# A change to a kernel

A Trainium2 kernel in raw Bass. Each change is traced through the code before it is run; then its result is given, and at the end why.

## The kernel

This version passes the check below. Parts that the changes do not touch are left out, as marked.

~~~python
from contextlib import ExitStack
import concourse.bass as bass
from concourse import mybir
P = 128
G = 4
HEADS = 4
NEG_SLOPE = 0.2
EPS = 1e-5
BIG = 3e38
FAR = 1e30
RING = 4
class Count:
# ... lines 13 to 26 left out
def gnn_kernel(nc, x, src, dst, e128, e32, lin_W, att_src, att_dst, lin_edge_W, att_edge, bias,
# ... lines 28 to 34 left out
    NT = G * GROUPS
# ... lines 36 to 38 left out
    assert GROUPS % 2 == 0 and D == 2 * P and KE * G == P and e128.shape[1] == P
# ... lines 40 to 46 left out
    assert len(M0) == 4 and R0 <= 32 and R0 % 2 == 0
    assert M1[-1][1] < C1
# ... lines 49 to 52 left out
    assert SW - TC >= T0
# ... lines 54 to 82 left out
    def need(eng, sem, n):
        if not (isinstance(n, int) and n <= 0):
            eng.wait_ge(sem, n)
    def early(g, n):
        return isinstance(g, int) and g < n
    def late(g, n):
        return isinstance(g, int) and g + n >= GROUPS
# ... lines 90 to 97 left out
    with top:
        def alloc(stack, name, shape, dt=f32):
            return stack.enter_context(nc.sbuf_tensor(name, shape, dt))
        def sem(name):
            return top.enter_context(nc.semaphore(name))
# ... lines 103 to 107 left out
        B = [top.enter_context(nc.psum_tensor(f"bank{i}", [P, 512], f32)) for i in range(8)]
        ident = alloc(top, "ident", [P, P])
        identh = alloc(top, "identh", [P, P], f16)
        ones = alloc(top, "ones", [P, P])
        upto = alloc(top, "upto", [P, P])
        after = alloc(top, "after", [P, P])
# ... lines 114 to 128 left out
        ph = ExitStack()
        with ph:
# ... lines 131 to 141 left out
            with nc.Block() as block:
                @block.gpsimd
                def _(pool):
                    c = Count(pool, s_const)
                    c.did(nc.gpsimd.memset(ident[:], 0.0))
                    c.did(nc.gpsimd.memset(ones[:], 1.0))
# ... lines 148 to 151 left out
                    c.did(nc.gpsimd.affine_select(out=ident[:], in_=ident[:], compare_op=ALU.not_equal,
# ... lines 153 to 159 left out
                    c.did(nc.gpsimd.tensor_copy(identh[:], ident[:]))
# ... lines 161 to 197 left out
                def _(dve):
# ... lines 199 to 223 left out
                    for k in range(2):
                        c.did(nc.vector.tensor_copy(wst[:, k, 0:D], B[k][:, 0:D]))
                    dve.wait_ge(s_mm, 2)
                    for k in range(2):
                        c.did(nc.vector.tensor_copy(wst[:, k, D:XW], B[2 + k][:, 0:8]))
                    c.wait()
                    for r in range(4):
                        c.did(nc.vector.tensor_copy(wedge[r * KE:(r + 1) * KE, r * HEADS:(r + 1) * HEADS],
                                                    B[4][r * KE:(r + 1) * KE, 0:HEADS]))
                @block.tensor
                def _(pe):
                    pe.wait_ge(s_const, 8)
                    pe.wait_ge(s_attl, 16 * (3 * HEADS + 27))
                    for k in range(2):
                        for c in range(2):
                            t = nc.tensor.transpose(B[k][:, c * P:(c + 1) * P], lw[:, c, k * P:(k + 1) * P], ident[:])
                    t.then_inc(s_mm, 1)
                    for k in range(2):
                        for c in range(2):
                            nc.tensor.matmul(B[2 + k][:, 0:8], lw[:, c, k * P:(k + 1) * P], ab[:, c, 0:8],
                                             start=(c == 0), stop=(c == 1))
                    for c in range(2):
                        t = nc.tensor.matmul(B[4][:, 0:HEADS], le4[:, c, :, :].rearrange("p r k -> p (r k)"),
# ... lines 247 to 252 left out
        with srt:
# ... lines 254 to 268 left out
            XB = B[6]
            XR, XQ = divmod(N - (UNITS - 1) * U * P, P)
            X_LAST = (XR > 0) + (XQ > 0)
            assert 0 < XR * P + XQ <= U * P
# ... lines 273 to 291 left out
            def turn_x(pe, u, s, k, last):
                pe.wait_ge(x_loaded[s], 16 * (k + 1) + 16 * (X_LAST - 1) * last)
                need(pe, xt_a, u)
                for j in range(U):
                    for h in range(2):
                        o = nc.tensor.transpose(XB[:, (h * U + j) * P:(h * U + j + 1) * P], xin[s][:, j, h * P:(h + 1) * P],
                                                ident[:])
# ... lines 299 to 322 left out
            with ph:
# ... lines 324 to 336 left out
                HB, OB, KB, EB, AB = B[1], B[2:6], B[2:4], B[7], B[0]
# ... lines 338 to 340 left out
                with nc.Block() as block:
# ... lines 342 to 365 left out
                    def _(pe):
                        def turn_e(g, s, i, last):
                            pe.wait_ge(e_ld[s], 16 * (i + 1) + 16 * last)
                            need(pe, h_ea, 2 * g - 1)
                            nc.tensor.transpose(EB[:, 0:P], ein[s][:, :, :].rearrange("p t k -> p (t k)"), ident[:])\
# ... lines 371 to 374 left out
                        def body(g, s, i, last):
# ... lines 376 to 382 left out
                            if not late(g, 1):
# ... lines 384 to 387 left out
                            if not late(g, 1):
                                turn_e(g + 1, 1 - s, i1, late(g, 2))
                        pe.wait_ge(h_rows, 2)
                        for q in range(2):
                            for c in range(NC):
                                o = nc.tensor.transpose(KB[q][:, c * P:(c + 1) * P], krf[q][:, c, :], ident[:])
# ... lines 394 to 398 left out
                        nc.tensor.matmul(OB[0][:, 0:NT], ones[:], hist[:], start=True, stop=True)
                        nc.tensor.matmul(OB[2][:, 0:NT], after[:], hist[:], start=True, stop=True).then_inc(h_psum, 1)
                    @block.vector
                    def _(dve):
                        c = Count(dve, h_chain)
                        dve.wait_ge(h_loaded, KEYS)
                        for q in range(2):
                            nc.vector.tensor_copy(krf[q][:], kr[q][:]).then_inc(h_rows, 1)
                        dve.wait_ge(h_psum, 1)
                        for q in range(2):
                            c.did(nc.vector.tensor_copy(KF[q][:], KB[q][:, 0:NT]))
                            c.did(nc.vector.tensor_copy(KI[:, q, 0:NT], KB[q][:, 0:NT]))
                        c.wait()
                        for q in range(2):
                            c.did(nc.vector.tensor_scalar(ki[q][:], KI[:, q, 0:NT], P - 1, None, ALU.bitwise_and))
                            c.did(nc.vector.tensor_scalar(ki[2 + q][:], KI[:, q, 0:NT], 7, None, ALU.arith_shift_right))
                        c.wait()
                        for q in range(2):
                            c.did(nc.vector.tensor_copy(LO[q][:], ki[q][:]))
                            c.did(nc.vector.tensor_copy(HI[q][:], ki[2 + q][:]))
                        c.wait()
                        for j in range(G):
                            one_hots(0, 0, j, h_oh, (0,))
                        c.did(nc.vector.tensor_copy(PD[:, :, 0], KF[0][:]))
                        c.did(nc.vector.tensor_copy(PD[:, :, 1].bitcast(i32), KI[:, 1, 0:NT]))
                        c.did(nc.vector.memset(PD[:, :, 6:8], 0.0))
                        def body(g, s, i, last):
                            if not late(g, 1):
                                need(dve, h_acc, g)
                            for j in range(U):
                                if not late(g, 1):
                                    for k in range(2):
                                        one_hots(g + 1, 1 - s, 2 * j + k, h_oh, (0,))
                                evacuate_x(dve, g, s, i, j, OB[s * U + j])
                        groups(dve, body)
                        dve.wait_ge(h_acc, GROUPS)
                        nc.vector.tensor_copy(hist[:], HB[:, 0:NT]).then_inc(h_rows, 1)
                        dve.wait_ge(h_rows, 3)
                        dve.wait_ge(h_psum, 2)
                        c.step(nc.vector.tensor_copy(tot[0][:], OB[0][:, 0:NT]))
                        c.step(nc.vector.tensor_tensor_scan(cum[:], tot[0][:], tot[0][:], 0.0, ALU.add, ALU.max))
                        c.step(nc.vector.tensor_tensor(cum[:], cum[:], tot[0][:], ALU.subtract))
                        c.step(nc.vector.tensor_tensor(start[:], cum[:], OB[2][:, 0:NT], ALU.add))
                        c.step(nc.vector.tensor_scalar(tot[1][:], hist[:], 0.0, OOB, ALU.is_equal, ALU.mult))
                        c.did(nc.vector.tensor_tensor(heads[:], tot[1][:], start[:], ALU.add))
                        c.step(nc.vector.scalar_tensor_tensor(tot[0][:], start[:], -1.0 - NP, hist[:],
                                                              ALU.add, ALU.add))
                        c.step(nc.vector.scalar_tensor_tensor(tot[1][:], hist[:], 0.0, tot[0][:],
                                                              ALU.is_gt, ALU.mult))
                        c.did(nc.vector.tensor_scalar(lastd[:], tot[1][:], float(NP), None, ALU.add))
                    @block.scalar
                    def _(act):
                        def copy_e(g, s):
                            act.wait_ge(h_e, 2 * g + 1)
                            nc.scalar.copy(eT[s][:], EB[:, 0:P]).then_inc(h_ea, 1)
                        def keep_e(g):
                            act.wait_ge(h_e, 2 * g + 2)
                            nc.scalar.copy(PD[:, bass.ds(g * G, G), 2:6], AB[:, 0:G * HEADS].rearrange("p (t h) -> p t h", t=G))\
                                .then_inc(h_ea, 1)
                        def body(g, s, i, last):
                            if not late(g, 1):
                                copy_x(act, g + 1, 1 - s)
                            keep_e(g)
                            if not early(g, 1):
                                store_x(act, g - 1, 1 - s)
                            if not late(g, 1):
                                copy_e(g + 1, 1 - s)
                        copy_x(act, 0, 0)
                        copy_e(0, 0)
                        groups(act, body)
                        store_x(act, GROUPS - 1, 1)
            ph = ExitStack()
            with ph:
# ... lines 472 to 477 stand in the diff
                cnt = [alloc(ph, f"earlier{s}", [P, G]) for s in range(2)]
                rk = [alloc(ph, f"rank{s}", [P, G]) for s in range(2)]
                ri = [alloc(ph, f"rank_int{s}", [P, G], i32) for s in range(2)]
                kcol = [alloc(ph, f"key_col{s}", [P, G]) for s in range(2)]
                hx = [alloc(ph, f"r_head_rows{s}", [P, G], i32) for s in range(2)]
                pd = [alloc(ph, f"by_dst{s}", [P, G, 8]) for s in range(2)]
                sn = [alloc(ph, f"r_s_dst{s}", [P, G, HEADS]) for s in range(2)]
                ds_st = sems("r_ds_stored")
                r_init, r_oh, r_kc, r_tk, r_upd = sem("r_init"), sem("r_oh"), sem("r_key_col"), sem("r_tk"), sem("r_upd")
                r_ott, r_look, r_ot, r_tab, r_eq, r_rank = (sem("r_ott"), sem("r_look"), sem("r_ot"), sem("r_tab"),
                                                            sem("r_eq"), sem("r_rank"))
                r_pay, r_ch = sem("r_pay"), sem("r_chain")
                with nc.Block() as block:
                    @block.sync
                    def _(sp):
                        def body(g, s, i, last):
                            load_x(sp, GROUPS + g, s, last)
                        groups(sp, body)
                    @block.gpsimd
                    def _(pool):
                        def body(g, s, i, last):
                            pool.wait_ge(r_pay, g + 1)
                            pool.sem_inc(turn, 1)
                            for j in range(G):
                                pool.indirect_dma_start(
                                    out=DS, out_offset=bass.IndirectOffsetOnAxis(ap=ri[s][:, j:j + 1], axis=0),
                                    in_=pd[s][:, j, :], in_offset=None).then_inc(ds_st[s], 16)
                                pool.indirect_dma_start(
                                    out=DS, out_offset=bass.IndirectOffsetOnAxis(ap=hx[s][:, j:j + 1], axis=0),
                                    element_offset=8, in_=sn[s][:, j, :], in_offset=None,
                                    bounds_check=NP - 1, oob_is_err=False).then_inc(ds_st[s], 16)
                        groups(pool, body)
                        for s in range(2):
                            pool.wait_ge(ds_st[s], 16 * 2 * G * PAIRS)
                    @block.scalar
                    def _(act):
                        def body(g, s, i, last):
                            if isinstance(g, int) and g == 0:
                                act.wait_ge(r_init, 1)
                            need(act, r_upd, g)
                            need(act, r_look, G * (g - 1))
                            nc.scalar.copy(tab[s][:], B[0][:, 0:NT]).then_inc(r_tab, 1)
                            act.wait_ge(r_ott, g + 1)
                            nc.scalar.copy(oT[s][:], OT).then_inc(r_ot, 1)
                            if not early(g, 1):
                                store_x(act, GROUPS + g - 1, 1 - s)
                            if not late(g, 1):
                                copy_x(act, GROUPS + g + 1, 1 - s)
                        copy_x(act, GROUPS, 0)
                        groups(act, body)
                        store_x(act, UNITS - 1, 1)
                        for s in range(2):
                            act.wait_ge(xp_stored[s], 16 * GROUPS)
                    @block.tensor
                    def _(pe):
                        nc.tensor.matmul(B[0][:, 0:NT], ident[:], start[:], start=True, stop=True).then_inc(r_init, 1)
                        def spread(g, s):
                            pe.wait_ge(r_kc, g + 1)
                            need(pe, r_eq, G * g)
                            for j in range(G):
                                o = nc.tensor.transpose(KB[:, j * P:(j + 1) * P], kcol[s][:, j:j + 1].to_broadcast([P, P]),
                                                        ident[:])
                            o.then_inc(r_tk, 1)
                        def body(g, s, i, last):
                            u = GROUPS + g
                            pe.wait_ge(r_oh, g + 1)
                            need(pe, r_ot, g)
                            for j in range(G):
                                o = nc.tensor.transpose(OT[:, j * P:(j + 1) * P], ohlo[0][s][:, j, :], identh[:])
                            o.then_inc(r_ott, 1)
                            for j in range(G):
                                first = isinstance(g, int) and g == 0 and j == 0
                                nc.tensor.matmul(B[1][:, 0:NT], ohlo[1][s][:, j, :], ohhi[1][s][:, j, :],
                                                 start=first, stop=last and j == G - 1)
                            pe.wait_ge(r_tab, g + 1)
                            for j in range(G):
                                o = nc.tensor.matmul(B[0][:, 0:NT], ohlo[0][s][:, j, :], ohhi[0][s][:, j, :],
                                                     start=False, stop=True, skip_group_check=True)
                            o.then_inc(r_upd, 1)
                            project(pe, u, s, 0, XO, U * u)
                            pe.wait_ge(r_ot, g + 1)
                            for j in range(G):
# ... lines 560 to 565 stand in the diff
                                    turn_x(pe, u + 1, 1 - s, PAIRS + (i if s == 0 else i + 1), late(g, 2))
                            if not late(g, 1):
                                spread(g + 1, 1 - s)
                        turn_x(pe, GROUPS, 0, PAIRS, False)
                        spread(0, 0)
                        groups(pe, body)
                    @block.vector
                    def _(dve):
                        c = Count(dve, r_ch)
                        c.did(nc.vector.memset(prior[:, 0:(G - 1) * P], 1.0))
                        c.did(nc.vector.tensor_copy(prior[:, (G - 1) * P:G * P], upto[:]))
                        def keys(g, s):
                            need(dve, r_look, 4 * (g - 1))
                            nc.vector.tensor_copy(kcol[s][:], KF[0][:, bass.ds(g * G, G)]).then_inc(r_kc, 1)
                        def equal(g, s, j):
                            w = (j + 1) * P
                            nc.vector.scalar_tensor_tensor(eqj[j % 2][:, 0:w], KB[:, 0:w], kcol[s][:, j:j + 1],
                                                           prior[:, G * P - w:G * P], ALU.is_equal, ALU.mult,
                                                           accum_out=cnt[s][:, j:j + 1]).then_inc(r_eq, 1)
                        def find(g, s, j):
                            t = g * G + j
                            dve.wait_ge(r_look, t + 1)
                            dve.wait_ge(r_eq, t + 1)
                            nc.vector.tensor_tensor_reduce(
                                out=lkj[j % 2][:], in0=UB[j % 2][:, 0:NT], in1=ohhi[0][s][:, j, :], scale=1.0,
                                scalar=cnt[s][:, j:j + 1], op0=ALU.mult, op1=ALU.add,
                                accum_out=rk[s][:, j:j + 1]).then_inc(r_rank, 1)
                        keys(0, 0)
                        for j in range(G):
                            one_hots(0, 0, j, r_oh, (0, 1))
                        c.wait()
                        def body(g, s, i, last):
                            t4, u = bass.ds(g * G, G), GROUPS + g
                            if not late(g, 1):
                                keys(g + 1, 1 - s)
                            dve.wait_ge(r_tk, g + 1)
                            equal(g, s, 0)
                            for j in range(G):
                                if j < G - 1:
                                    equal(g, s, j + 1)
                                if not late(g, 1):
                                    one_hots(g + 1, 1 - s, j, r_oh, (0, 1))
                                find(g, s, j)
                                if j % 2 == 0:
                                    evacuate_x(dve, u, s, PAIRS + i, j // 2, XO)
                            need(dve, ds_st[s], 16 * 2 * G * i)
                            nc.vector.tensor_copy(pd[s][:], PD[:, t4, :])
                            nc.vector.tensor_copy(hx[s][:], heads[:, t4])
                            dve.wait_ge(sd_ok, U * (g + 1))
                            nc.vector.tensor_copy(sn[s][:], SD[:, t4, :])
                            dve.wait_ge(r_rank, 4 * (g + 1))
                            nc.vector.tensor_scalar(ri[s][:], rk[s][:], -1.0, None, ALU.add).then_inc(r_pay, 1)
                        groups(dve, body)
                        c.step(nc.vector.tensor_scalar(lkj[0][:], B[1][:, 0:NT], 1.0, None, ALU.max))
                        nc.vector.reciprocal(rcn[:], lkj[0][:])
        CH = pieces(NT, P)
# ... lines 622 to 627 stand in the diff
            sh = [alloc(ph, f"m_head_s{s}", [P, G, HEADS]) for s in range(2)]
            sr = [alloc(ph, f"m_src{r}", [P, G], i32) for r in range(RING)]
            xg = [alloc(ph, f"xg{r}", [P, G, MW]) for r in range(RING)]
            msg = [alloc(ph, f"msg{s}", [P, G, MW]) for s in range(2)]
            lg = [alloc(ph, f"m_logit{s}", [P, G, HEADS]) for s in range(2)]
            ks = [alloc(ph, f"m_key_scaled{s}", [P, G, HEADS]) for s in range(2)]
            TH = G * HEADS
            kt = [alloc(ph, f"m_turned_keys{s}", [TH, 2, P]) for s in range(2)]
            lk = [alloc(ph, f"m_turned{s}", [TH, P]) for s in range(2)]
            lr = alloc(ph, "m_leaky", [TH, P])
            rf = [alloc(ph, f"m_reset{s}", [TH, P + 1]) for s in range(2)]
            sd = [alloc(ph, f"m_s_dst{s}", [TH, P]) for s in range(2)]
            mf = alloc(ph, "m_max_f", [TH, P])
            mb = alloc(ph, "m_max_b", [TH, P])
            em = [alloc(ph, f"m_shifted{s}", [TH, 2, P]) for s in range(2)]
            sel = [alloc(ph, f"m_sel{s}", [P, G, P]) for s in range(2)]
            ct = [alloc(ph, f"ct{s}", [P, G, CW]) for s in range(2)]
            ds_ld, xg_ld, ct_st = sems("m_ds_loaded"), sems("m_x_gathered", RING), sems("m_ct_stored")
            m_src, m_ks, m_key, m_sel, m_log, m_lt = (sem("m_src"), sem("m_key_scaled"), sem("m_key"), sem("m_sel"),
                                                      sem("m_logit"), sem("m_logit_t"))
            m_em, m_eb, m_exp = sem("m_shifted"), sem("m_shifted_back"), sem("m_exp_and_max")
# ... lines 649 to 655 stand in the diff
                    sp.wait_ge(f_key, 1)
                    with nc.allow_non_contiguous_dma(reason="one word of each tile"):
                        for c, (a, n) in enumerate(CH):
                            sp.dma_start(fk[0:n, c:c + 1], DS[a * P:(a + n) * P, :].rearrange("(t p) w -> t p w", p=P)[:, 0, 0:1])\
                                .then_inc(f_ld, 16)
                        sp.wait_ge(f_s, 16 * len(CH))
                        for c, (a, n) in enumerate(CH):
                            sp.dma_start(DS[a * P:(a + n) * P, :].rearrange("(t p) w -> t p w", p=P)[:, 0, 8:8 + HEADS],
                                         fs[0:n, c, :]).then_inc(f_ld, 16)
                    sp.wait_ge(f_ld, 32 * len(CH))
                    def body(g, s, i, last):
                        need(sp, ds_ld[s], 16 * i)
                        sp.dma_start(ds[:, bass.ds(g * G, G), :], tiles(DS, g)[:, :, 0:12]).then_inc(ds_ld[s], 16)
                    groups(sp, body)
                @block.gpsimd
                def _(pool):
                    pool.wait_ge(f_key, 2)
                    for c, (a, n) in enumerate(CH):
                        pool.indirect_dma_start(
                            out=fs[0:n, c, :], out_offset=None, in_=XP, element_offset=D + HEADS,
                            in_offset=bass.IndirectOffsetOnAxis(ap=fi[0:n, c:c + 1], axis=0)).then_inc(f_s, 16)
                    def body(g, r, u):
                        pool.wait_ge(m_src, g + 1)
                        need(pool, m_msg, G * (g - RING + 1))
                        pool.sem_inc(turn, 1)
                        for j in range(G):
                            pool.indirect_dma_start(
                                out=xg[r][:, j, :], out_offset=None, in_=XP,
                                in_offset=bass.IndirectOffsetOnAxis(ap=sr[r][:, j:j + 1], axis=0))\
                                .then_inc(xg_ld[r], 16)
                    rings(pool, body)
# ... lines 687 to 692 stand in the diff
                    c.wait()
                    base0, STEPS = c.n, 5
                    dve.wait_ge(f_ld, 16 * len(CH))
                    nc.vector.tensor_copy(fi[:], fk[:]).then_inc(f_key, 1)
                    def sources(g, r, u):
                        dve.wait_ge(ds_ld[r % 2], 16 * (2 * u + r // 2 + 1))
                        nc.vector.tensor_copy(sr[r][:], ds[:, bass.ds(g * G, G), 1].bitcast(i32)).then_inc(m_src, 1)
                    def logits(g, r, u):
                        dve.wait_ge(xg_ld[r], 16 * G * (u + 1))
                        nc.vector.tensor_tensor(lg[r % 2][:], ds[:, bass.ds(g * G, G), 2:6], xg[r][:, :, D:MW], ALU.add)\
                            .then_inc(m_log, 1)
                    def fill(g, r):
                        s, k = r % 2, kt[r % 2]
                        dve.wait_ge(m_lk, 2 * g + 1)
                        c.at(base0 + g * STEPS)
                        c.step(nc.vector.tensor_tensor(rf[s][:, 1:P], k[:, 0, 0:P - 1], k[:, 0, 1:P], ALU.subtract))
                        nc.vector.tensor_tensor_scan(sd[s][:], rf[s][:, 0:P], k[:, 1, :], -BIG, ALU.add, ALU.max)\
                            .then_inc(m_em, 1)
                    def maxima(g, r):
                        e, b = em[r % 2], rf[r % 2]
                        dve.wait_ge(m_lk, 2 * g + 2)
                        c.at(base0 + g * STEPS)
                        c.n = 1
                        c.step(nc.vector.scalar_tensor_tensor(lr[:], lk[r % 2][:], NEG_SLOPE, lk[r % 2][:], ALU.mult, ALU.max))
                        c.did(nc.vector.tensor_tensor_scan(mf[:], b[:, 0:P], lr[:], -BIG, ALU.add, ALU.max))
                        c.did(nc.vector.tensor_tensor_scan(mb[:, ::-1], b[:, P:0:-1], lr[:, ::-1], -BIG, ALU.add, ALU.max))
                        c.wait()
                        c.step(nc.vector.tensor_tensor(e[:, 1, :], mf[:], mb[:], ALU.max))
                        assert c.n == STEPS
                        nc.vector.tensor_tensor(e[:, 0, :], lr[:], e[:, 1, :], ALU.subtract).then_inc(m_em, 1)
                    def select(g, r):
# ... lines 724 to 730 stand in the diff
                        dve.wait_ge(m_exp, 2 * g + 1)
                        for j in range(G):
                            nc.vector.tensor_tensor(m[:, j, 0:D].rearrange("p (h d) -> p h d", h=HEADS),
                                                    xg[r][:, j, 0:D].rearrange("p (h d) -> p h d", h=HEADS),
                                                    m[:, j, D:MW].unsqueeze(2).to_broadcast([P, HEADS, HD]),
                                                    ALU.mult).then_inc(m_msg, 1)
                    def body(g, r, u):
                        r1, r3 = (r + 1) % RING, (r + 3) % RING
                        if not late(g, 3):
                            sources(g + 3, r3, u + (r + 3) // RING)
                        if not late(g, 1):
                            logits(g + 1, r1, u + (r + 1) // RING)
                        message(g, r)
                        if not late(g, 1):
                            maxima(g + 1, r1)
                            select(g + 1, r1)
                        if not late(g, 2):
                            fill(g + 2, r)
                    for g in range(3):
                        sources(g, g, 0)
                    fill(0, 0)
                    logits(0, 0, 0)
                    maxima(0, 0)
                    select(0, 0)
                    fill(1, 1)
                    rings(dve, body)
                @block.tensor
# ... lines 758 to 766 stand in the diff
                        need(pe, m_lk, 2 * g)
                        nc.tensor.transpose(LT[0:TH, 0:P], ks[s][:].rearrange("p t h -> p (t h)"), ident[:])
                        nc.tensor.transpose(LT[0:TH, P:2 * P], sh[s][:].rearrange("p t h -> p (t h)"), ident[:])\
                            .then_inc(m_lt, 1)
                    def turned(g, s):
                        pe.wait_ge(m_log, g + 1)
                        pe.wait_ge(m_em, 2 * g + 1)
                        pe.wait_ge(m_lk, 2 * g + 1)
                        nc.tensor.matmul(LT[0:TH, 0:P], lg[s][:].rearrange("p t h -> p (t h)"), ident[:], start=True, stop=False)
                        nc.tensor.matmul(LT[0:TH, 0:P], ident[0:TH, 0:TH], sd[s][:], start=False, stop=True).then_inc(m_lt, 1)
                    def back(g, s):
                        pe.wait_ge(m_em, 2 * g + 2)
                        need(pe, m_exp, 2 * g)
                        pe.sem_inc(pturn, 1)
                        for k in range(2):
                            o = nc.tensor.transpose(EB[:, k * TH:(k + 1) * TH], em[s][:, k, :], ident[0:TH, 0:TH])
                        o.then_inc(m_eb, 1)
                    def sums(g, s):
                        pe.wait_ge(m_sel, g + 1)
                        for j in range(G):
                            pe.wait_ge(m_msg, G * g + j + 1)
                            need(pe, m_ct, G * (g - 1) + j + 1)
                            nc.tensor.matmul(SB[j][:, 0:MW], sel[s][:, j, :], msg[s][:, j, :], start=True, stop=True)\
                                .then_inc(m_sum, 1)
# ... lines 791 to 807 stand in the diff
                def _(act):
                    def scaled(g, s, i):
                        act.wait_ge(ds_ld[s], 16 * (i + 1))
                        need(act, m_sel, g - 1)
                        nc.scalar.copy(sh[s][:], ds[:, bass.ds(g * G, G), 8:8 + HEADS])
                        nc.scalar.mul(ks[s][:], ds[:, bass.ds(g * G, G), 0:1].to_broadcast([P, G, HEADS]), FAR).then_inc(m_ks, 1)
                    def turned_keys(g, s):
                        act.wait_ge(m_lt, 2 * g + 1)
                        need(act, m_em, 2 * g - 2)
                        nc.scalar.copy(kt[s][:].rearrange("p k n -> p (k n)"), LT[0:TH, 0:2 * P]).then_inc(m_lk, 1)
                    def turned(g, s):
                        act.wait_ge(m_lt, 2 * g + 2)
                        need(act, m_em, 2 * g - 2)
                        nc.scalar.copy(lk[s][:], LT[0:TH, 0:P]).then_inc(m_lk, 1)
                    def exponentials(g, s, i):
                        act.wait_ge(m_eb, g + 1)
                        need(act, m_sum, G * (g - 1))
                        nc.scalar.activation(msg[s][:, :, D:MW], EB[:, 0:TH].rearrange("p (t h) -> p t h", t=G), ACT.Exp)\
                            .then_inc(m_exp, 1)
                        need(act, ct_st[s], 16 * i)
                        nc.scalar.copy(ct[s][:, :, MW:CW], EB[:, TH:2 * TH].rearrange("p (t h) -> p t h", t=G)).then_inc(m_exp, 1)
                    def body(g, s, i, last):
                        if not late(g, 2):
                            scaled(g + 2, s, i + 1)
                        if not late(g, 1):
                            turned(g + 1, 1 - s)
                        for j in range(G):
                            act.wait_ge(m_sum, G * g + j + 1)
                            nc.scalar.copy(ct[s][:, j, 0:MW], SB[j][:, 0:MW]).then_inc(m_ct, 1)
                        if not late(g, 1):
                            exponentials(g + 1, 1 - s, i if s == 0 else i + 1)
                        if not late(g, 2):
                            turned_keys(g + 2, s)
                        act.wait_ge(m_ct, G * (g + 1))
                        act.wait_ge(m_exp, 2 * (g + 1))
                        act.dma_start(tiles(CT, g), ct[s][:]).then_inc(ct_st[s], 16)
                    scaled(0, 0, 0)
                    scaled(1, 1, 0)
                    turned_keys(0, 0)
                    turned(0, 0)
                    turned_keys(1, 1)
                    exponentials(0, 0, 0)
                    groups(act, body)
                    for s in range(2):
                        act.wait_ge(ct_st[s], 16 * PAIRS)
        ph = ExitStack()
        with ph:
            own = alloc(ph, "own", [P, NC, P, DW])
            tl = alloc(ph, "tails", [P, NC, CW])
            hd = alloc(ph, "heads", [P, NC, CW])
            eqj = alloc(ph, "z_eq", [P, NC, P])
            kk = alloc(ph, "z_ends", [P, NC, 2])
            cnt = alloc(ph, "z_count", [P, NC])
            posi = alloc(ph, "z_row0_int", [P, NC], i32)
            pos = alloc(ph, "z_row0", [P, NC])
            hi = alloc(ph, "z_head_rows", [P, NC], i32)
            rf = alloc(ph, "z_reset", [HEADS, NT + 1])
            mf = alloc(ph, "z_max_f", [HEADS, NT])
            mb = alloc(ph, "z_max_b", [HEADS, NT])
            mk = alloc(ph, "z_max", [HEADS, NT + 1])
            same = alloc(ph, "z_same", [HEADS, NT])
            gone = alloc(ph, "z_gone", [HEADS, NT])
            mkb = alloc(ph, "z_max_carried", [HEADS, NT])
            mc = alloc(ph, "z_max_col", [P, NC, 2, HEADS])
            et = alloc(ph, "z_exp_tail", [P, NC, HEADS])
            mask = alloc(ph, "z_mask", [P, NC, NT])
            mh = alloc(ph, "z_max_head", [P, NC, HEADS])
# ... lines 875 to 881 left out
            CB = (B[5], B[6], B[7], B[0])
            with nc.Block() as block:
# ... lines 884 to 915 left out
                def _(dve):
# ... lines 917 to 930 left out
                    for c, (a, n) in enumerate(CH):
                        k.did(nc.vector.scalar_tensor_tensor(eqj[0:n, c, :], own[0:n, c, :, 0], own[0:n, c, 0, 0:1], ones[0:n, :],
# ... lines 933 to 938 left out
                    k.step(nc.vector.tensor_copy(gone[:], B[2][0:HEADS, 0:NT]))
                    k.did(nc.vector.tensor_tensor(rf[:, 1:NT], gone[:, 0:NT - 1], gone[:, 1:NT], ALU.subtract))
                    k.did(nc.vector.tensor_tensor(same[:, 1:NT], gone[:, 0:NT - 1], B[1][0:HEADS, 1:NT], ALU.is_equal))
                    k.wait()
                    k.did(nc.vector.tensor_tensor_scan(mf[:], rf[:, 0:NT], B[0][0:HEADS, 0:NT], -BIG, ALU.add, ALU.max))
                    k.did(nc.vector.tensor_tensor_scan(mb[:, ::-1], rf[:, NT:0:-1], B[0][0:HEADS, NT - 1::-1], -BIG,
# ... lines 945 to 951 left out
                    for c, (a, n) in enumerate(CH):
                        nb = CH[c][1]
                        o = nc.vector.scalar_tensor_tensor(mask[0:n, c, a:a + nb], B[3][0:n, a:a + nb], kk[0:n, c, 1:2],
                                                           after[0:n, 0:nb], ALU.is_equal, ALU.mult)
                        if a + nb < NT:
                            o = nc.vector.tensor_scalar(mask[0:n, c, a + nb:NT], B[3][0:n, a + nb:NT], kk[0:n, c, 1:2], None,
# ... lines 958 to 960 left out
                    for c, (a, n) in enumerate(CH):
                        k.did(nc.vector.tensor_copy(mc[0:n, c, :, :], B[4][0:n, c * 8:c * 8 + 8].rearrange("p (k h) -> p k h", k=2)))
# ... lines 963 to 968 left out
                    def weighted(a, w):
                        k.did(nc.vector.tensor_tensor(
                            a[:, :, 0:D].rearrange("p c (h d) -> p c h d", h=HEADS),
                            a[:, :, 0:D].rearrange("p c (h d) -> p c h d", h=HEADS),
                            w.unsqueeze(3).to_broadcast([P, NC, HEADS, HD]), ALU.mult))
# ... lines 974 to 997 left out
                def _(pe):
                    pe.wait_ge(z_ready, 1)
                    pe.wait_ge(z_tl, 16 * len(CH))
                    for c, (a, n) in enumerate(CH):
                        i = ident[0:n, 0:n]
                        nc.tensor.transpose(B[0][0:HEADS, a:a + n], tl[0:n, c, MW:CW], i)
                        for q in range(2):
                            nc.tensor.transpose(B[1 + q][0:HEADS, a:a + n], kk[0:n, c, q:q + 1].to_broadcast([n, HEADS]), i)
                        o = nc.tensor.transpose(B[3][:, a:a + n], kk[0:n, c, 0:1].to_broadcast([n, P]), i)
                    o.then_inc(z_pe, 1)
                    pe.wait_ge(z_ready, 2)
                    for c, (a, n) in enumerate(CH):
                        i = ident[0:HEADS, 0:HEADS]
                        nc.tensor.transpose(B[4][0:n, c * 8:c * 8 + 4], mk[:, 1 + a:1 + a + n], i)
                        o = nc.tensor.transpose(B[4][0:n, c * 8 + 4:c * 8 + 8], mkb[:, a:a + n], i)
# ... lines 1013 to 1019 left out
        ph = ExitStack()
        with ph:
# ... lines 1022 to 1046 left out
            XB = (B[0], B[1])
            PB_BANK = [B[2 + k] for k in range(6)]
            with nc.Block() as block:
# ... lines 1050 to 1057 left out
                def _(pool):
# ... lines 1059 to 1076 left out
                    def body(g, s, i, last):
                        power(g, s)
                        if not late(g, 2):
# ... lines 1080 to 1082 left out
                def _(dve):
# ... lines 1084 to 1093 left out
                    def row(g, s, i, last):
# ... lines 1095 to 1099 left out
                        cr.step(nc.vector.tensor_tensor(ea[s][:], ea[s][:], den[s][:].unsqueeze(1).to_broadcast(
                            [P, 2, G, HEADS]), ALU.mult))
                        need(dve, n_x1, g - 1)
                        for k, (w, a) in enumerate(((we[s][:], cg[s][:, :, 0:D]), (xpn[s][:, :, 0:D], xpn[s][:, :, 0:D]))):
                            wh, ah = (b.rearrange("p t (h d) -> p t h d", h=HEADS) for b in (w, a))
                            cr.did(nc.vector.tensor_tensor(wh, ah, ea[s][:, k].unsqueeze(3).to_broadcast([P, G, HEADS, HD]),
# ... lines 1106 to 1109 left out
                        assert cr.n == 7
# ... lines 1111 to 1137 left out
                    def body(g, s, i, last):
# ... lines 1139 to 1141 left out
                        if not late(g, 1):
# ... lines 1143 to 1146 left out
                        if not late(g, 1):
                            row(g + 1, 1 - s, i if s == 0 else i + 1, late(g, 2))
# ... lines 1149 to 1157 left out
                def _(pe):
                    def transposes(g, s):
                        pe.wait_ge(n_x1, g + 1)
                        need(pe, n_lo, 2 * g)
                        for k in range(2):
                            for j in range(G):
                                o = nc.tensor.transpose(XB[k][:, j * P:(j + 1) * P], x1[s][:, j, k * P:(k + 1) * P], ident[:])
# ... lines 1165 to 1188 left out
                def _(act):
# ... lines 1190 to 1224 left out
                    def body(g, s, i, last):
                        if not early(g, 1):
                            high(g - 1, 1 - s)
                        if not late(g, 1):
# ... lines 1229 to 1246 left out
        ph = ExitStack()
        with ph:
# ... lines 1249 to 1261 left out
            sel = alloc(ph, "u_sel", [P, G // 2, 3, P], f32r)
# ... lines 1263 to 1275 left out
            TB, LB, QB, CB = (B[0], B[1]), (B[2], B[3], B[4]), (B[5], B[6]), B[7]
            NK = [n for _, n in M0[:3]] + [T0]
            with nc.Block() as block:
# ... lines 1279 to 1290 left out
                def _(pool):
# ... lines 1292 to 1316 left out
                    def body(g, s, i, last):
                        if not late(g, 2):
                            free(g + 2)
                        for h in range(G // 2):
                            for j in (2 * h, 2 * h + 1):
                                if not late(g, 2):
# ... lines 1323 to 1332 left out
                def _(pe):
                    pe.wait_ge(v_init, 1)
                    def transposes(g, s, k):
# ... lines 1336 to 1342 left out
                        for j in range(G):
                            o = nc.tensor.transpose(TB[k % 2][0:n, j * P:(j + 1) * P], pb[s][:, j, a:a + n], ident[:])
                        o.then_inc(p_t, 1)
                    def edges(g, s, i, last):
                        pe.wait_ge(ed_ld[s], 16 * (i + 1) + 16 * last)
                        pe.wait_ge(v_hk, 4 * g + 3)
                        for j in range(G):
                            o = nc.tensor.transpose(TB[0][:, j * P:(j + 1) * P], ed[s][:, j, :], ident[:])
# ... lines 1351 to 1380 left out
                    def combine(g, s, h):
# ... lines 1382 to 1388 left out
                        for n, (k, m, j, q) in enumerate(terms):
                            o = nc.tensor.matmul(CB[:, k * D:(k + 1) * D], sel[:, h, m, :], mg[s][q][:, j, :],
                                                 start=(n in (0, 4)), stop=(n in (3, 5)))
                        o.then_inc(p_c, 1)
                    def body(g, s, i, last):
                        ahead, r = not late(g, 1), i if s == 0 else i + 1
# ... lines 1395 to 1410 left out
                        if ahead:
                            edges(g + 1, 1 - s, r, late(g, 2))
# ... lines 1413 to 1426 left out
                def _(act):
# ... lines 1428 to 1458 left out
                    def body(g, s, i, last):
                        ahead = not late(g, 1)
# ... lines 1461 to 1487 left out
                def _(dve):
# ... lines 1489 to 1505 left out
                    def add_rest(g, s):
# ... lines 1507 to 1510 left out
                        nc.vector.tensor_tensor(
                            pb[s][:, :, TC:SW].rearrange("p t (k w) -> p t k w", k=3)[:, :, :, 0:R0],
                            pb[s][:, :, A0:F0].unsqueeze(2).to_broadcast([P, G, 3, R0]),
                            pa[s][:, :, A0:F0].unsqueeze(2).to_broadcast([P, G, 3, R0]), ALU.add).then_inc(v_sum, 1)
# ... lines 1515 to 1532 left out
                    def select(g, s, i):
# ... lines 1534 to 1537 left out
                        for h in range(G // 2):
                            a, b = 2 * h, 2 * h + 1
                            nc.vector.scalar_tensor_tensor(sel[:, h, 0, :], kb[s][:, a * P:b * P], kf[s][:, a:a + 1],
                                                           upto[:], ALU.is_equal, ALU.mult, accum_out=cnt[s][:, a:a + 1])
                            o = nc.vector.scalar_tensor_tensor(sel[:, h, 1:3, :].rearrange("p m n -> p (m n)"),
# ... lines 1543 to 1559 left out
                    def body(g, s, i, last):
                        ahead = not late(g, 1)
# ... lines 1562 to 1566 left out
                        if not late(g, 3):
# ... lines 1568 to 1573 left out
                        if late(g, 1):
# ... lines 1575 to 1588 left out
                        if not late(g, 2):
# ... lines 1590 to 1592 left out
                        if not late(g, 2):
# ... lines 1594 to 1609 left out
        ph = ExitStack()
        with ph:
# ... lines 1612 to 1622 left out
            assert left % ROWS == 0
# ... lines 1624 to 1706 left out
~~~

## The check

Each version is built for the chip and then run in the instruction-level simulator with its race detector on. The run must end, and the outputs must be finite and agree with the reference within bounds. A version can fail by a data race, a semaphore race, a deadlock, NaN or inf, wrong values, a read of memory that it has not written, or a refusal by the build. The simulator fills memory that was never written with NaN and refuses most reads of bytes that still belong to an earlier tile.

## Change 1, to the kernel above

~~~diff
--- before.py
+++ after.py
@@ -472,6 +472,8 @@
                 tab = [alloc(ph, f"table{k}", [P, NT]) for k in range(2)]
                 oT = [alloc(ph, f"ohloT{k}", [P, G * P]) for k in range(2)]
                 OT, KB, UB, XO = B[3][:, 0:G * P // 2].bitcast(f16), B[2], (B[4], B[5]), B[7]
+                IDLE = 512 - 392
+                assert NT <= 392
                 prior = alloc(ph, "prior", [P, G * P])
                 eqj = [alloc(ph, f"eq{k}", [P, G * P]) for k in range(2)]
                 lkj = [alloc(ph, f"found{k}", [P, NT]) for k in range(2)]
@@ -560,6 +562,9 @@
                                 need(pe, r_rank, G * g + j - 1)
                                 nc.tensor.matmul(UB[j % 2][:, 0:NT], oT[s][:, j * P:(j + 1) * P], tab[s][:], start=True, stop=True)\
                                     .then_inc(r_look, 1)
+                                if not late(g, 1):
+                                    nc.tensor.matmul(B[1][:, 512 - IDLE:512], ident[:], ones[:, 0:IDLE],
+                                                     start=False, stop=False, skip_group_check=True)
                                 if j == 1:
                                     project(pe, u, s, 1, XO, U * u + 1)
                                 if j == 2 and not late(g, 1):
@@ -622,6 +627,7 @@
         ph = ExitStack()
         with ph:
             ds = alloc(ph, "ds", [P, NT, 12])
+            idle2 = alloc(ph, "m_idle", [P, 2 * P])
             fk = alloc(ph, "first_keys", [P, NC])
             fi = alloc(ph, "first_keys_int", [P, NC], i32)
             fs = alloc(ph, "first_s_dst", [P, NC, HEADS])
@@ -649,7 +655,7 @@
             m_lk = sem("m_logit_row")
             f_ld, f_key, f_s = sem("m_first_loaded"), sem("m_first_keys"), sem("m_first_s_dst")
             m_msg, m_sum, m_ct, m_ch = sem("m_msg"), sem("m_sum"), sem("m_ct"), sem("m_chain")
-            KB, LT, EB, SB = B[0:2], B[2], B[3], B[4:8]
+            KB, IB, LT, EB, SB = B[0], B[1], B[2], B[3], B[4:8]
             with nc.Block() as block:
                 @block.sync
                 def _(sp):
@@ -687,6 +693,7 @@
                 @block.vector
                 def _(dve):
                     c = Count(dve, m_ch)
+                    nc.vector.memset(idle2[:], 1.0)
                     nc.vector.memset(fk[:], 0.0).then_inc(f_key, 1)
                     for s in range(2):
                         c.did(nc.vector.memset(rf[s][:], 0.0))
@@ -724,7 +731,7 @@
                         s = r % 2
                         dve.wait_ge(m_key, g + 1)
                         need(dve, m_sum, G * (g - 1))
-                        nc.vector.tensor_tensor(sel[s][:], KB[s][:].rearrange("p (t n) -> p t n", t=G),
+                        nc.vector.tensor_tensor(sel[s][:], KB[:].rearrange("p (t n) -> p t n", t=G),
                                                 ks[s][:, :, 0:1].to_broadcast([P, G, P]), ALU.is_equal).then_inc(m_sel, 1)
                     def message(g, r):
                         m = msg[r % 2]
@@ -758,9 +765,9 @@
                 def _(pe):
                     def spread(g, s):
                         pe.wait_ge(m_ks, g + 1)
-                        need(pe, m_sel, g - 1)
+                        need(pe, m_sel, g)
                         for j in range(G):
-                            o = nc.tensor.transpose(KB[s][:, j * P:(j + 1) * P], ks[s][:, j, 0:1].to_broadcast([P, P]), ident[:])
+                            o = nc.tensor.transpose(KB[:, j * P:(j + 1) * P], ks[s][:, j, 0:1].to_broadcast([P, P]), ident[:])
                         o.then_inc(m_key, 1)
                     def turned_keys(g, s):
                         pe.wait_ge(m_ks, g + 1)
@@ -791,17 +798,22 @@
                     def body(g, s, i, last):
                         if not late(g, 1):
                             turned(g + 1, 1 - s)
+                            spread(g + 1, 1 - s)
+                        idle(1)
                         sums(g, s)
                         if not late(g, 1):
                             back(g + 1, 1 - s)
                         if not late(g, 2):
                             turned_keys(g + 2, s)
-                            spread(g + 2, s)
+                        idle(2)
+                    def idle(n):
+                        for _ in range(n):
+                            nc.tensor.matmul(IB[:, 0:2 * P], ident[:], idle2[:], start=True, stop=True)
+                    pe.wait_ge(f_key, 1)
                     turned_keys(0, 0)
                     spread(0, 0)
                     turned(0, 0)
                     turned_keys(1, 1)
-                    spread(1, 1)
                     back(0, 0)
                     groups(pe, body)
                 @block.scalar
~~~

### Trace

1. Hunks in order.
   - Rank phase: constants `IDLE = 512 - 392` (120) and `assert NT <= 392`.
   - Rank PE body: after each lookup matmul, when `not late(g, 1)`, an extra matmul into `B[1][:, 392:512]` with `start=False, stop=False`, from `ident` and `ones[:, 0:120]`.
   - Message phase: new SBUF tensor `idle2`, [P, 256] fp32, 1 KiB per partition.
   - Bank naming: `KB` shrinks from `B[0:2]` to `B[0]`; `IB` is `B[1]`; `LT`, `EB`, `SB` follow.
   - DVE: `memset(idle2[:], 1.0)` before the `fk` memset that increments `f_key`.
   - `select` reads `KB` instead of `KB[s]`.
   - `spread` waits `m_sel` at g instead of g - 1 and writes `KB`.
   - PE body: `spread(g + 1, 1 - s)` moves to the front, `idle(1)` and `idle(2)` are added, `wait_ge(f_key, 1)` is added, and the prologue loses `spread(1, 1)`.

2. Shapes of the rank matmul. `ident[:]` is [128,128] fp32 and `ones[:, 0:IDLE]` is [128,120] fp32, so the output is 128 x 120 in columns 392 to 511 of one bank. Both are SBUF operands of TensorE and the output is PSUM fp32. `ones` and `ident` are written by the setup block and its `s_const` wait precedes the first PE use. NT is not printed as a number. The structure (UNITS = 2·GROUPS units of two tiles, NT = 4·GROUPS) fits many sizes, and the constant 392 is evidently the drawn NT; the assert cannot be evaluated from the printed lines, and nothing printed contradicts it.

3. Does the extra matmul spoil the counts that accumulate in `B[1][:, 0:NT]`? The count matmuls come first in each body. At g = 0, j = 0 `first` is true, so `start=True` clears the written-bits. The Trainium skill's PSUM page says that this clears the whole 2 KiB bank of the written quadrants, columns 392 to 511 included. The first extra matmul runs later in that same body, finds its bits clear and overwrites; later ones add 1. It has no `start`, so it never clears the bits of 0:NT. With NT at most 392 the columns are disjoint, and both outputs cover all 128 partitions, so the per-quadrant bit rule does no harm. Old unwritten bytes in those columns are replaced, not added to. No printed line of this phase reads columns 392 and up.

4. Is an extra write to `B[1]` unordered with the DVE read `tensor_scalar(lkj[0][:], B[1][:, 0:NT], ...)`, a bank collision? The extra matmul is skipped at g = GROUPS - 1. The DVE read follows the last body's `wait_ge(r_rank, 4 * (g + 1))`, hence the `find` of the last tile, hence `r_look` of the last lookup matmul. That lookup is behind every extra matmul and every count matmul in PE order. The TensorE page says matmuls start and complete in program order, so the read is ordered. The guard `if not late(g, 1)` is what closes it.

5. Group bookkeeping: the count group is open from the first matmul until `stop=last and j == G - 1`. The extra matmul neither starts nor stops and carries `skip_group_check=True`; the final count matmul still closes the group after all extra ones. The other writes in the loop body go to `B[3]`, `B[0]`, `B[4]`, `B[5]`, `B[7]`, `B[6]`, `B[2]`; none is `B[1]`.

6. `idle2` initialisation. Who writes it before PE reads it? DVE memsets it, then memsets `fk` with `.then_inc(f_key, 1)`; PE does `pe.wait_ge(f_key, 1)` before the prologue and so before `groups(pe, body)`. The memset carries no increment of its own. VectorE is a strict FIFO and its next op, if it is held, waits for the pipe to empty, but the skill warns that this drain is no visibility fence for a following read. Here the consumer waits for the completion of the following op, not merely for its start. Between that wait and the first `idle` stand `turned(0, 0)`, which waits `m_log`, and `back(0, 0)`, which waits `m_em` at 2: many later DVE completions, several behind `c.wait()`. The bytes are in place, and the order chain is through the same queue.

7. Can `f_key` be met by the wrong increment? It rises to 1 by `fk` and to 2 by `fi`, both from DVE in order, and nothing clears it. PE at 1, `sp` at 1 and `pool` at 2 have distinct meanings. `f_key` reaches 1 without a wait on PE, so no cycle arises.

8. One bank for `KB`. `spread(g)` overwrites what `select(g-1)` reads. `select(k)` raises `m_sel` to k + 1, so select(g-1) is done at `m_sel >= g`: exactly `need(pe, m_sel, g)`. First trips: spread(0) needs 0, skipped; spread(1) in body 0 needs 1, which is `select(0)` of the DVE prologue. In a middle trip, body 10, spread(11) needs 11, which is select(10). Last: body GROUPS-2 does spread(GROUPS-1), and body GROUPS-1 does none. Total spreads are GROUPS, and `select(g)` waiting `m_key >= g + 1` matches.

9. Does the move make a cycle? In PE body g, turned(g+1) waits for fill(g+1), done at the end of DVE body g-1, then spread(g+1) waits `m_sel >= g + 1`, which is select(g), before that fill in DVE order. So the wait is already met. It also needs `m_ks >= g + 2`, scaled(g+1), issued in ACT body g-1 (prologue for g = 0). Then sums(g) waits message(g), which DVE reaches through logits(g+1) and `m_exp >= 2g + 1` from exponentials(g) in ACT body g-1. DVE then runs maxima(g+1), waiting `m_lk` from ACT turned(g+1), which PE has already fed. select(g+1) has its `m_key` from the moved spread. back(g+1) waits maxima(g+1). ACT's scaled(g+2) waits `m_sel >= g + 1`, again select(g). No edge points forward.

10. Prologue without `spread(1, 1)`: DVE needs only select(0), fed by spread(0), and fill(1), fed by turned_keys(1) through `m_lk >= 3`. back(0, 0) waits `m_em >= 2`, from maxima(0). It proceeds.

11. Lifetime of `ks`, now read later by spread, and of `sh`. ACT scaled(g) overwrites slot g % 2 after `m_sel >= g - 1`, which is select(g-2), which followed `m_key` of spread(g-2). Was turned_keys(g-2), reader of `sh`, covered too? It stands in PE body g-4 while spread(g-2) stands in body g-3, so it is earlier in PE order. In the prologue turned_keys(0) precedes spread(0), and turned_keys(1) precedes body 0. Covered.

12. `IB`: after the change `select` and `spread` use only `B[0]`, so `B[1]` has no reader in this block. The idle output of 256 fp32 columns fits the bank, `start=True` clears only that bank, and the turned group in `B[2]` is untouched. `idle` is defined after `body` but before `groups` calls it.

13. At the end, `idle(2)` in the last body has no semaphore, and the next phase reuses `idle2`'s space and `B[1]`. PE writes `B[1]` there itself, in order, before `z_pe`. The SBUF reuse crosses a Block boundary; the rank block likewise ends with the unsignalled `reciprocal(rcn[:], lkj[0][:])`, so the boundary likely orders engine work. Growth of 1 KiB is small.

14. No fault was found. The riskiest access is the extra accumulation in the open count bank; it is closed by `start=first` preceding it, disjoint columns, and the `not late(g, 1)` guard. The single `KB` bank is closed by `need(pe, m_sel, g)`. What remains open is the unseen value of NT and the group check. The forecast is a pass.

Verdict before the run: it passes the check (chance of passing: 88 in 100).

### Result

The version passed the check. It also gave the right result on a Trainium2 chip.

## Why change 1 passed

A near version failed with a data race:

~~~text
PsumBankConflict: PSUM bank conflict (core 0): DVE READ(bank1) and the earlier PE WRITE(bank1) both use PSUM bank 1, partitions 0-31, and nothing orders them: the earlier instruction is PE instruction #4529 and engine DVE is only synchronized with PE instructions through #4528.
Prior Instruction I-1814 :  PE Matmult out=[dt.float32@bank1_set+392:[[512, 128], [1, 120]]] in=[dt.float32@ones_set:[[128, 128], [1, 120]], dt.float32@ident_set:[[128, 128], [1, 128]]] start_tensor_calc=False stop_tensor_calc=False tile_size=(128, 128) tile_position=(0, 0) 
[cut]
~~~

From that version to this one:

~~~diff
--- before.py
+++ after.py
@@ -563,6 +563,7 @@
                                 nc.tensor.matmul(UB[j % 2][:, 0:NT], oT[s][:, j * P:(j + 1) * P], tab[s][:], start=True, stop=True)\
                                     .then_inc(r_look, 1)
-                                nc.tensor.matmul(B[1][:, 512 - IDLE:512], ident[:], ones[:, 0:IDLE],
-                                                 start=False, stop=False, skip_group_check=True)
+                                if not late(g, 1):
+                                    nc.tensor.matmul(B[1][:, 512 - IDLE:512], ident[:], ones[:, 0:IDLE],
+                                                     start=False, stop=False, skip_group_check=True)
                                 if j == 1:
                                     project(pe, u, s, 1, XO, U * u + 1)
~~~

The riskiest place is the idle matmul that writes `B[1][:, 512 - IDLE:512]`, because DVE reads that bank after its loop with `tensor_scalar(lkj[0][:], B[1][:, 0:NT], 1.0, None, ALU.max)`. The columns are disjoint, but the PSUM page says that disjoint columns of one bank and quadrant still collide, so only an order can protect the read.

DVE's last wait on PE for this is `dve.wait_ge(r_look, t + 1)` in `find` for the last tile. `r_look` is raised by the lookup matmul, and the idle matmul stands after it with no increment. Without a guard, the idle matmul behind the very last lookup lies beyond everything DVE has waited for. The near version's message says this: the PE write is `#4529` at `bank1_set+392`, and DVE is synchronized only through `#4528`, which is likely that last lookup.

`if not late(g, 1):` drops the idle matmuls of the last group. The last remaining one then precedes the last group's lookups in PE order, which the TensorE page says is also completion order, so the `r_look` wait covers it. The counts stay right because `start=first` precedes every idle write and `start=False` clears no bits.

The trace in hindsight. The forecast was right. Step 4 decided it: it named the DVE read of `B[1]`, the `r_look` chain and the guard, which is the line the near version lacks. Step 2 is loose at "the constant 392 is evidently the drawn NT": that was a guess, since the assert only bounds NT by 392; the pass shows the bound holds. Step 13 rested on a guess that the boundary between Blocks orders engine work; the run reported no fault there. The pass also settles step 14's doubt about the group check. The order chain for the single `KB` bank in steps 8 and 9 recounts correctly.

To carry over. When filler matmuls without an increment go into a PSUM bank and quadrant that another engine reads, check that the last of them precedes, in PE order, a matmul or a drain whose increment the reader waits for; disjoint columns do not replace that order.
